# A change to a kernel

A Trainium2 kernel in raw Bass. Each change is traced through the code before it is run; then its result is given, and at the end why.

## The inputs

From the reference program:

~~~python
kernel_name = 'mk_adj_preln_d2_adj_r2_103d2d'
_drawn_inputs = setup_inputs
def setup_inputs(seed: int=0):
    np.random.seed(seed)
    _w = jnp.asarray
    def _rec_inputs():
        import jax
        import jax.numpy as jnp
        _gk = jax.random.key(seed)
        x = -0.000929 + 1 * jax.random.normal(jax.random.fold_in(_gk, 1), (4096, 128), jnp.float32)
        _w = (1.0 + jnp.arange(4096, dtype=jnp.float32)) ** (-0.5)
        _w = _w / _w.mean()
        _pij = jnp.clip(0.000976562 * _w[:, None] * _w[None, :], 0.0, 1.0)
        _a = jax.random.uniform(jax.random.fold_in(_gk, 2), (4096, 4096)) < _pij
        _a = jnp.logical_or(_a, jnp.eye(4096, dtype=bool))
        _af = _a.astype(jnp.float32)
        adj = _af
        return (x, adj)
    x, adj = _rec_inputs()
    def _L0_gnn_setup():
        import jax, jax.numpy as jnp
        import numpy as np
        N = 4096
        D = 128
        EDGE_P = 0.005
        key = jax.random.key(seed)
        kx, ka, kb = jax.random.split(key, 3)
        x = jax.random.normal(kx, (N, D), dtype=jnp.float32)
        adj = (jax.random.uniform(ka, (N, N)) < EDGE_P).astype(jnp.float32)
        adj = jnp.maximum(adj, jnp.eye(N, dtype=jnp.float32))
        beta = jax.random.uniform(kb, (1,), dtype=jnp.float32)
        return {'x': x, 'adj': adj, 'beta': beta}
    _L0_gnn_all = _L0_gnn_setup()
    _L0_gnn_in = {k: v for k, v in _L0_gnn_all.items() if k in ('beta',)}
    del _L0_gnn_all
    def _L1_gnn_setup():
        import jax, jax.numpy as jnp
        import numpy as np
        key = jax.random.key(seed)
        k1, k2, k3, k4 = jax.random.split(key, 4)
        n, in_dim, out_dim = (8192, 128, 128)
        h = jax.random.normal(k1, (n, in_dim), dtype=jnp.float32)
        adj = jax.random.uniform(k2, (n, n), dtype=jnp.float32)
        W_self = jax.random.normal(k3, (in_dim, out_dim), dtype=jnp.float32) * (1.0 / np.sqrt(in_dim))
        W_neigh = jax.random.normal(k4, (in_dim, out_dim), dtype=jnp.float32) * (1.0 / np.sqrt(in_dim))
        return {'h': h, 'adj': adj, 'W_self': W_self, 'W_neigh': W_neigh}
    _L1_gnn_all = _L1_gnn_setup()
    _L1_gnn_in = {k: v for k, v in _L1_gnn_all.items() if k in ('W_self', 'W_neigh')}
    del _L1_gnn_all
    return {'x': x, 'adj': adj, 'L0_gnn_beta': _L0_gnn_in['beta'], 'L1_gnn_W_self': _L1_gnn_in['W_self'], 'L1_gnn_W_neigh': _L1_gnn_in['W_neigh']}
def setup_inputs(seed=0):
    import zlib
    import numpy as np
    out = dict(_drawn_inputs(seed))
    spreads = {}
    factors = {}
    for name, (base, spread) in spreads.items():
        noise = np.random.default_rng([zlib.crc32(name.encode()), seed]).standard_normal(out[name].shape)
        drawn = base * np.exp(spread * noise) if base else spread * noise
        out[name] = jnp.asarray(drawn.astype(out[name].dtype))
    for name, factor in factors.items():
        out[name] = (out[name] * factor).astype(out[name].dtype)
    return out
~~~

## The kernel

This version passes the check below. Parts that the changes do not touch are left out, as marked.

~~~python
import concourse.bass as bass
from concourse import mybir
from contextlib import ExitStack
def gnn_program(nc, x_in, adj_in, beta_in, w_self_in, w_neigh_in, out):
    fp32, fp16, fp8 = mybir.dt.float32, mybir.dt.float16, mybir.dt.float8e4
    u8, i32 = mybir.dt.uint8, mybir.dt.int32
    ALU, ACT = mybir.AluOpType, mybir.ActivationFunctionType
    N, D = x_in.shape
    P = 128
    T = N // P
    ROWS = 512
    TPS = ROWS // P
    NS = N // ROWS
    PAIR, _, _ = pair_order(N)
    NP = len(PAIR)
    FAR = [k for k in range(NP) if PAIR[k][2]]
# ... lines 17 to 31 stand in the diff
    EPS = 1e-5
    EPS_COS = 1e-7
    PLAIN = 2.01
# ... lines 35 to 37 left out
    TW = 2 * D + 1
    XP = 4
    TX = T // XP
# ... lines 41 to 45 left out
    with ctx:
        def sb(name, shape, dt):
            return ctx.enter_context(nc.sbuf_tensor(name, shape, dt))
        def sem(name):
            return ctx.enter_context(nc.semaphore(name))
        adj_tb = sb("adj_t", [P, NS * T * ROWS], u8)
        x_sb = sb("x_sb", [P, T * AW], fp32)
        table = sb("table", [P, T * TW], fp16)
        unit_t = sb("unit_t", [P, 2 * N], fp16)
        stage = sb("stage", [P, 4 * TILE], fp32)
        word = sb("word", [P, 2 * TILE], fp32)
# ... lines 57 to 66 stand in the diff
        word16, near16, far16 = [b[:, :].bitcast(fp16) for b in (word, near, far)]
        room = [0] * NS
        def early(g, count):
            at = g * T * ROWS + 8 * ROWS + room[g]
            room[g] += 4 * count
            assert room[g] <= (T - 8) * ROWS
            return adj_t[:, at:at + 4 * count].bitcast(fp32)
# ... lines 74 to 84 left out
            return half[:, (a - lo) * D:(b - lo) * D]
        def by_tile(ap):
            return ap.rearrange("p (t d) -> p t d", d=D)
# ... lines 88 to 105 stand in the diff
        beta = small[:, 0:1]
        beta_s = small[:, 1:2]
        exp_scale = small[:, 2:3]
# ... lines 109 to 113 left out
        den_s = small[:, 16:20]
        rden = small[:, 20:24]
# ... lines 116 to 124 left out
        x_v3 = x_sb[:, :].rearrange("p (t a) -> p t a", a=AW)
        def x_row(t):
            return x_sb[:, t * AW:t * AW + D]
        def unit_hi(t, tiles):
            at = t // TPS * 2 * ROWS + t % TPS * P
            return unit_t[:, at:at + tiles * P]
        def unit_lo(t, tiles):
            at = t // TPS * 2 * ROWS + ROWS + t % TPS * P
            return unit_t[:, at:at + tiles * P]
        def h2_rows(a, b):
            return unit_t[:, :].bitcast(fp32)[:, a * D:b * D]
        def near_adj(k):
            s, p, _ = PAIR[k]
            at = (s * T + 2 * p) * ROWS
            return slice(at, at + TILE)
        def far_adj(k, flat):
            s, p, _ = PAIR[k]
            g = p * 2 // TPS
# ... lines 143 to 154 stand in the diff
            return table[:, t * TW + lo:t * TW + hi]
        tab_v = table[:, :].rearrange("p (t w) -> p t w", w=TW)
        def acc_bank(s, b):
            return (2 if s == NS - 1 else 0) + b
        def acc(s, t, lo=0, hi=D + 1):
            return ps[:, acc_bank(s, t // 2), (t % 2) * AW + lo:(t % 2) * AW + hi]
        FAR_ACC, TURN = 2, 3
        def far_acc(c, lo=0, hi=D + 1):
            return ps[:, FAR_ACC, c * AW + lo:c * AW + hi]
        def denominators(s):
            b = acc_bank(s, 0)
            return ps[:, b:b + 2, 0:2 * AW].rearrange("p b (h a) -> p b h a", h=2)[:, :, :, D]
        def two_rows(bank):
# ... lines 168 to 175 left out
        def half(buffer16, k, c, t, part, tiles=1):
# ... lines 177 to 179 left out
        HIGH, LOW = 1, 0
# ... lines 181 to 184 left out
        s_w = sem("weights_loaded")
# ... lines 186 to 209 left out
        s_adjd = sem("near_adj_ready")
        s_adjt_p = sem("far_adj_by_gpsimd")
        s_adjt_a = sem("far_adj_by_scalar")
        s_scores = sem("score_chunk_ready")
        s_exp = sem("exp_chunk_ready")
        s_elo = sem("word_chunk_ready")
# ... lines 216 to 220 left out
        s_spill = sem("far_rows_added")
        s_evac = sem("acc_bank_evacuated")
        s_var2 = sem("variance2_ready")
# ... lines 224 to 232 stand in the diff
        s_inv = sem("inverse_norms_loaded")
        s_inv_eps = sem("scaled_inverse_norms_ready")
# ... lines 235 to 245 stand in the diff
        def _(sp):
# ... lines 247 to 255 stand in the diff
                s = PAIR[k][0]
                if k >= 2:
                    sp.wait_ge(s_adjd, k - 1)
                sp.dma_start(stage[:, k % 2 * TILE:(k % 2 + 1) * TILE], adj_in[tile]).then_inc(s_near_in[k % 2], 16)
                tile += 1
                if PAIR[k][2]:
                    m = FAR_BEFORE[k]
                    if m >= 2:
                        sp.wait_ge(far_sem(m), m // 2)
                    sp.dma_start(stage[:, (2 + m % 2) * TILE:(3 + m % 2) * TILE], adj_in[tile]).then_inc(s_far_in[m % 2], 16)
                    tile += 1
# ... lines 267 to 282 stand in the diff
        def _(pool):
            pool.memset(c_scale, HS).then_inc(s_first, 1)
            pool.memset(c_minus, -1.0).then_inc(s_first, 1)
            pool.memset(neg_half, -0.5).then_inc(s_first, 1)
            pool.memset(ident, 0.0).then_inc(s_ident, 1)
            pool.memset(ones_w, 1.0).then_inc(s_ident, 1)
            pool.memset(no_edge[:, D:D + 1], N * TINY).then_inc(s_first, 1)
            pool.memset(tab_v[:, :, 2 * D:TW], 1.0).then_inc(s_first, 1)
            pool.wait_ge(s_ident, 2)
            pool.affine_select(out=ident, in_=ident, compare_op=ALU.not_equal, fill=1.0, base=0,
                               pattern=[[-1, P]], channel_multiplier=1).then_inc(s_ident, 1)
# ... lines 294 to 299 left out
            def inverse_std(i):
                part = slice(i * TX, (i + 1) * TX)
                pool.wait_ge(s_var, i + 1)
                pool.tensor_tensor(rstd[:, part], var_e[:, part], neg_half, ALU.pow).then_inc(s_rstd, 1)
            def inverse_norm(i):
                part = slice(i * TX, (i + 1) * TX)
                pool.wait_ge(s_norm2, i + 1)
                pool.tensor_tensor(rnorm[:, part], norm2_g[:, part], neg_half, ALU.pow).then_inc(s_rnorm, 1)
# ... lines 308 to 311 left out
            def convert(k):
                slot = k % 2
                pool.wait_ge(s_near_in[slot], (k // 2 + 1) * 16)
                pool.tensor_scalar(adj_tb[:, near_adj(k)], stage[:, slot * TILE:(slot + 1) * TILE], FP8_ONE, 0.0,
                                   ALU.mult, ALU.add).then_inc(s_adjd, 1)
            def mask_near(k):
                pool.wait_ge(s_elo, 2 * (k + 1))
                pool.wait_ge(s_adjd, k + 1)
                if k >= 2:
                    pool.wait_ge(s_pvd, k - 1)
                pool.tensor_tensor(ring(near, k), ring(word, k), adj_t[:, near_adj(k)], ALU.mult).then_inc(s_near, 1)
# ... lines 323 to 327 left out
            def convert_far(k):
                m = FAR_BEFORE[k]
                pool.wait_ge(s_far_in[0], (m // 2 + 1) * 16)
                if m == FAR_BEFORE[FIRST[2]]:
                    pool.wait_ge(s_tab, NS)
                    pool.wait_ge(s_mean, 1)
                pool.tensor_scalar(far_adj(k, adj_tb), stage[:, 2 * TILE:3 * TILE].rearrange("p (t c) -> p t c", t=TPS),
                                   FP8_ONE, 0.0, ALU.mult, ALU.add).then_inc(s_adjt_p, 1)
# ... lines 336 to 349 left out
            pool.tensor_scalar(small_norm[0:1, :], least_all[0:1, :], -PLAIN * HS * HS, None, ALU.is_gt
                               ).then_inc(s_flag, 1)
            inverse_norm(3)
            units(7)
# ... lines 354 to 364 stand in the diff
                pool.wait_ge(s_var2, TPS * (s + 1))
                if s >= 2:
                    pool.wait_ge(s_h2, (s - 1) * TPS)
                pool.tensor_scalar(var, mv2(s)[:, :, 1], 1.0, EPS, ALU.mult, ALU.add).then_inc(s_pool2, 1)
# ... lines 369 to 371 left out
                pool.tensor_tensor(var, var, c_scale, ALU.mult).then_inc(s_pool2, 1)
                pool.wait_ge(s_pool2, at + 3)
                pool.tensor_tensor(mean, mv2(s)[:, :, 0], var, ALU.mult).then_inc(s_pool2, 1)
                pool.wait_ge(s_pool2, at + 4)
                pool.tensor_tensor(mean, mean, c_minus, ALU.mult).then_inc(s_rs2, 1)
            for k in range(NP):
# ... lines 378 to 380 left out
                    low_parts(k // 2)
                if k + LEAD < NP:
                    convert(k + LEAD)
# ... lines 384 to 403 stand in the diff
            def unit_high(g):
                act.wait_ge(s_tp, g + 1)
                act.activation(unit_hi(g * TPS, TPS), ps[:, transpose_bank(g), :], ACT.Copy).then_inc(s_uhi, 1)
            for i in range(XP):
                act.wait_ge(s_scales, i + 1)
                for t in range(i * TX, (i + 1) * TX):
                    act.activation(h_rows(t, t + 1), x_row(t), ACT.Relu, bias=bias_h[:, t:t + 1], scale=scale_h[:, t:t + 1]
# ... lines 411 to 416 left out
            for t in range(3 * TPS, 4 * TPS):
                act.activation(u_rows(t, t + 1), h_rows(t, t + 1), ACT.Copy, scale=rnorm_s[:, t:t + 1]).then_inc(s_unit_a, 1)
            def table_high(g):
                a, b = g * TPS, (g + 1) * TPS
                act.activation(tab_v[:, a:b, D:2 * D], by_tile(h_rows(a, b)), ACT.Copy).then_inc(s_hh, 1)
            act.wait_ge(s_flag, 1)
            any_small = act.value_load(small_norm[0:1, :], min_val=0, max_val=1)
            def convert(k):
                m = FAR_BEFORE[k]
                act.wait_ge(s_far_in[1], (m // 2 + 1) * 16)
                if m == FAR_BEFORE[FIRST[2]] + 1:
                    act.wait_ge(s_tab, NS)
                    act.wait_ge(s_mean, 1)
                act.activation(far_adj(k, adj_tb), stage[:, 3 * TILE:4 * TILE].rearrange("p (t c) -> p t c", t=TPS),
                               ACT.Copy, scale=float(FP8_ONE)).then_inc(s_adjt_a, 1)
# ... lines 432 to 436 left out
            def exps(k, general):
# ... lines 438 to 443 left out
                for c in range(2):
# ... lines 445 to 447 left out
                    act.activation(half(word16, k, c, 0, HIGH, TPS), score(k, c), ACT.Exp, bias=exp_bias, scale=exp_scale)
                    act.activation(score(k, c), score(k, c), ACT.Exp, bias=exp_bias, scale=exp_scale).then_inc(s_exp, 1)
            def second_h(s, a=0, b=TPS):
                act.wait_ge(s_rs2, s + 1)
                for i in range(a, b):
# ... lines 453 to 462 stand in the diff
                    if k == 1:
                        unit_high(2)
                    if k % 2 == 0 and 3 <= k // 2 + 1 < NS:
                        unit_high(k // 2 + 1)
                    if k == 0 or k % 2 == 1 and (k + 1) // 2 < NS:
# ... lines 468 to 479 stand in the diff
                act.wait_ge(s_rnorm, XP)
                act.dma_start(inv_row.rearrange("(t p) -> p t", p=P), rnorm, allow_slow_non_contiguous=True
# ... lines 482 to 503 stand in the diff
            def then(ins):
                steps[0] += 1
                ins.then_inc(s_step, 1)
                dve.wait_ge(s_step, steps[0])
            mv_v = mv.rearrange("p (t c) -> p t c", c=2)
            no_edge_two = no_edge[:, 0:D + 1].unsqueeze(1).broadcast_to([P, 2, D + 1])
            def variances(i):
                dve.wait_ge(s_x[i], 16)
                for t in range(i * TX, (i + 1) * TX):
                    last = dve.bn_stats(stats[:, t * 6:(t + 1) * 6], x_row(t))
                then(last)
                for t in range(i * TX, (i + 1) * TX):
                    last = dve.bn_aggr(mv[:, t * 2:(t + 1) * 2], stats[:, t * 6:(t + 1) * 6])
                then(last)
                dve.tensor_scalar(var_e[:, i * TX:(i + 1) * TX], mv_v[:, i * TX:(i + 1) * TX, 1], EPS, None,
                                  ALU.add).then_inc(s_var, 1)
            def scales(i):
                part = slice(i * TX, (i + 1) * TX)
                dve.wait_ge(s_rstd, i + 1)
                then(dve.tensor_scalar(scale_h[:, part], rstd[:, part], HS, None, ALU.mult))
                dve.scalar_tensor_tensor(bias_h[:, part], mv_v[:, part, 0], -1.0, scale_h[:, part],
                                         ALU.mult, ALU.mult).then_inc(s_scales, 1)
            def norms(i):
                part = slice(i * TX, (i + 1) * TX)
                for t in range(i * TX, (i + 1) * TX):
                    dve.wait_ge(s_h, t + 1)
                    last = dve.tensor_tensor_reduce(
                        out=u_rows(t, t + 1), in0=h_rows(t, t + 1), in1=h_rows(t, t + 1),
                        scale=1.0, scalar=0.0, op0=ALU.mult, op1=ALU.add, accum_out=norm2[:, t:t + 1])
                then(last)
                dve.tensor_scalar(norm2_g[:, part], norm2[:, part], 1e-20, None, ALU.max).then_inc(s_norm2, 1)
            def units(g):
                dve.wait_ge(s_rnorm, g * TPS // TX + 1)
                for t in range(g * TPS, (g + 1) * TPS):
                    dve.tensor_scalar(u_rows(t, t + 1), h_rows(t, t + 1), rnorm[:, t:t + 1], HS,
                                      ALU.mult, ALU.mult).then_inc(s_unit, 1)
# ... lines 540 to 580 left out
            def new_rows(s):
# ... lines 582 to 584 left out
                for b in range(2):
                    rows = x_v3[:, s * TPS + 2 * b:s * TPS + 2 * b + 2, 0:D + 1]
                    total = two_rows(acc_bank(s, b))
                    last = dve.tensor_tensor(total, total, no_edge_two if s == 0 else rows, ALU.add)
# ... lines 589 to 592 left out
                for t in range(TPS):
                    ins = dve.scalar_tensor_tensor(x_row(s * TPS + t), acc(s, t, 0, D), rden[:, t:t + 1],
                                                   x_again[:, t * D:(t + 1) * D], ALU.mult, ALU.add)
                    if t % 2 == 1:
                        ins.then_inc(s_evac, 1)
            def row_stats(s):
                dve.wait_ge(s_evac, 2 * (s + 1))
                for t in range(TPS):
                    done = step_of(dve.bn_stats(stats2[:, 6 * t:6 * (t + 1)], x_row(s * TPS + t)))
                return done
            def row_moments(s, done):
                dve.wait_ge(s_step, done)
# ... lines 605 to 608 left out
            def scale_scores(k, c):
# ... lines 610 to 613 left out
                dve.tensor_scalar(f, f, inv_eps[:, 2 * p + c:2 * p + c + 1], 1.0, ALU.mult, ALU.add).then_inc(s_factor, 1)
# ... lines 615 to 619 left out
                dve.tensor_tensor(score(k, c), score(k, c), f, ALU.mult).then_inc(s_scaled, 1)
            def low_part(k, c):
                dve.wait_ge(s_exp, 2 * k + c + 1)
                dve.tensor_tensor(half(word16, k, c, 0, LOW, TPS), score(k, c), half(word16, k, c, 0, HIGH, TPS), ALU.subtract
                                  ).then_inc(s_elo, 1)
            def mask_far(k):
# ... lines 626 to 630 left out
                dve.tensor_tensor(
                    ring(far, m).rearrange("p (c t n) -> p c t n", c=2, t=TPS),
                    ps[:, TURN:TURN + 2, :].rearrange("p c (t n) -> p c t n", t=TPS),
                    far_adj(k, adj_t).rearrange("p t (c n) -> p c t n", c=2), ALU.mult).then_inc(s_far, 1)
            def spill(k):
                s, p, _ = PAIR[k]
                rows = x_v3[:, 2 * p:2 * p + 2, 0:D + 1]
                dve.wait_ge(s_pvt, FAR_BEFORE[k] + 1)
                if s == 0:
                    dve.tensor_tensor(rows, two_rows(FAR_ACC), no_edge_two, ALU.add).then_inc(s_spill, 1)
                else:
# ... lines 642 to 647 stand in the diff
                        scale_scores(k, 0)
                        scale_scores(k, 1)
                    low_part(k, 0)
                    low_part(k, 1)
                unit_low(2)
                for k in range(NP):
                    s, at = PAIR[k][0], k - FIRST[PAIR[k][0]]
                    if s >= 1 and at == 0:
                        new_rows(s - 1)
                    if s >= 1 and at == 1:
                        done = row_stats(s - 1)
                        if s == NS - 1:
                            row_moments(s - 1, done)
                    if s >= 1 and at == 2:
                        row_moments(s - 1, done)
                    if k + 2 < NP:
# ... lines 664 to 669 left out
                    if k + 1 < NP and PAIR[k + 1][2]:
                        mask_far(k + 1)
                    if k + 2 < NP:
# ... lines 673 to 678 stand in the diff
            began = steps[0]
            with dve.If(any_small < 1):
                attention(False)
            steps[0] = began
            with dve.If(any_small > 0):
                dve.wait_ge(s_rnorm, XP)
# ... lines 685 to 737 stand in the diff
            def ring_free(*item):
                at = AT[item]
                if at >= 3:
# ... lines 741 to 746 stand in the diff
                if g in (0, 7):
                    pe.wait_ge(s_unit_p, TPS if g == 0 else 2 * TPS)
                elif g == 3:
# ... lines 750 to 752 left out
                ring_free("unit", g)
                for t in range(TPS):
                    last = pe.transpose(ps[:, transpose_bank(g), t * P:(t + 1) * P], u_rows(g * TPS + t, g * TPS + t + 1), ident)
                last.then_inc(s_tp, 1)
            def score_product(k, c, i):
# ... lines 758 to 762 left out
                j = unit_lo(2 * p + c, 1) if i == 0 else unit_hi(2 * p + c, 1)
                rows = unit_lo(s * TPS, TPS) if i == 1 else unit_hi(s * TPS, TPS)
                ins = pe.matmul(score(k, c), j, rows, start=i == 0, stop=i == 2)
                if i == 2:
                    ins.then_inc(s_scores, 1)
            def turn(k, c, t):
                m = FAR_BEFORE[k]
                if c == 0 and t == 0 and m >= 1:
                    pe.wait_ge(s_far, m)
                if t == 0:
                    pe.wait_ge(s_elo, 2 * k + c + 1)
# ... lines 774 to 779 stand in the diff
                        score_product(k, c, i)
            def turns(k):
                for c in range(2):
                    for t in range(TPS):
                        turn(k, c, t)
            def attend_far(k):
# ... lines 786 to 790 left out
                for c in range(2):
                    for t in range(TPS):
                        rows = s * TPS + t
                        high, low = half(far16, m, c, t, HIGH), half(far16, m, c, t, LOW)
                        pe.matmul(far_acc(c), high, tab(rows, D, TW), start=c == 0 and t == 0, stop=False,
                                  skip_group_check=True)
                        pe.matmul(far_acc(c, 0, D), high, tab(rows, 0, D), start=False, stop=False, skip_group_check=True)
                        last = pe.matmul(far_acc(c), low, tab(rows, D, TW), start=False, stop=t == TPS - 1,
                                         skip_group_check=True)
                last.then_inc(s_pvt, 1)
            def attend_near(k):
# ... lines 802 to 805 left out
                if first and s == NS - 1:
                    pe.wait_ge(s_spill, NT)
                    pe.wait_ge(s_far, NT)
                elif first and s >= 1:
                    pe.wait_ge(s_evac, 2 * s)
                pe.wait_ge(s_near, k + 1)
                for c in range(2):
                    for t in range(TPS):
                        rows = 2 * p + c
                        high, low = half(near16, k, c, t, HIGH), half(near16, k, c, t, LOW)
                        pe.matmul(acc(s, t), high, tab(rows, D, TW), start=first and c == 0 and t % 2 == 0, stop=False,
                                  skip_group_check=True)
                        pe.matmul(acc(s, t, 0, D), high, tab(rows, 0, D), start=False, stop=False, skip_group_check=True)
                        last = pe.matmul(acc(s, t), low, tab(rows, D, TW), start=False, stop=end and c == 1,
                                         skip_group_check=True)
                last.then_inc(s_pvd, 1)
            def sum_of_h(a, b):
                for t in range(a, b):
                    pe.wait_ge(s_h, t + 1)
                    last = pe.matmul(ps[:, 1, 0:D], ones_w, h_rows(t, t + 1), start=t == 0, stop=t == T - 1)
                if b == T:
                    last.then_inc(s_hsum, 1)
# ... lines 828 to 836 left out
            pe.wait_ge(s_mean, 1)
            for k in range(NP):
                if k + 2 < NP:
# ... lines 840 to 845 stand in the diff
                    attend_near(k)
                if k + 1 < NP and PAIR[k + 1][2]:
# ... lines 848 to 964 stand in the diff
    for s in range(steps):
        own, later = [2 * s, 2 * s + 1], [*range(2 * s + 2, pairs)]
        at = 0 if s == 0 else min(2, len(later) - 1) if later else 0
        mine = own + later if s == 0 or not later else later[:at] + own[:1] + later[at:at + 1] + own[1:] + later[at + 1:]
        order += [(s, p, p // 2 > s) for p in mine]
    return order, steps, pairs
def packed(adj):
# ... lines 972 to 977 left out
    tiles = []
    for s, p, both in order:
# ... lines 980 to 1000 left out
~~~

## The check

Each version is built for the chip and then run in the instruction-level simulator with its race detector on. The run must end, and the outputs must be finite and agree with the reference within bounds. A version can fail by a data race, a semaphore race, a deadlock, NaN or inf, wrong values, a read of memory that it has not written, or a refusal by the build. The simulator fills memory that was never written with NaN and refuses most reads of bytes that still belong to an earlier tile.

## Change 1, to the kernel above

~~~diff
--- before.py
+++ after.py
@@ -17,15 +17,24 @@
     NT = len(FAR)
     FAR_BEFORE = [sum(m < k for m in FAR) for k in range(NP + 1)]
     FIRST = [min(k for k in range(NP) if PAIR[k][0] == s) for s in range(NS)] + [NP]
+    EARLY = NS - 3
     RING = [("unit", 0), ("unit", 1), ("score", 0, 0), ("score", 0, 1), ("score", 1, 0), ("score", 1, 1), ("unit", 2)]
     for k in range(2, NP):
         RING += [("score", k, 0), ("score", k, 1)]
         if k % 2 == 0 and 3 <= k // 2 + 1 < NS:
             RING += [("unit", k // 2 + 1)]
+        for g in range(EARLY):
+            at = k - 2 - (FIRST[g + 1] + 8)
+            if at == 0:
+                RING += [("h2", g)]
+            if at in (1, 2):
+                RING += [("product", g, at - 1)]
+    RING += [("product", EARLY - 1, 1)]
     AT = {item: i for i, item in enumerate(RING)}
     TILE = 2 * ROWS
     AW = 130
     WS = 32.0
+    TS = 16.0
     HS = 256.0
     E_BITS = 14
     LN2 = 0.6931471805599453
@@ -57,10 +66,10 @@
         near = sb("near", [P, 2 * TILE], fp32)
         far = sb("far", [P, 2 * TILE], fp32)
         x_again = sb("x_again", [P, ROWS], fp32)
+        w_parts = sb("w_parts", [P, 4 * D], fp16)
         ident = sb("ident", [P, P], fp32)[:, :]
         inv_eps = sb("inv_eps", [P, T], fp32)[:, :]
         small = sb("small", [P, 92], fp32)
-        spare = sb("spare", [P, 512], fp32)
         no_edge = sb("no_edge", [P, AW], fp32)
         ps = ctx.enter_context(nc.psum_tensor("ps", [P, 8, 512], fp32))
         adj_t = adj_tb[:, :].bitcast(fp8)
@@ -88,18 +97,8 @@
         neg_half = small[:, 32:40]
         c_scale = small[:, 40:44]
         c_minus = small[:, 44:48]
-        room2 = [0]
-        def late(count, dt):
-            size = count * (2 if dt == fp16 else 4) // 4
-            ap = stage[:, room2[0]:room2[0] + size]
-            room2[0] += size
-            return ap if dt == fp32 else ap.bitcast(dt)
-        w_in = late(2 * D, fp32)
-        w_hi, w_lo = late(2 * D, fp16), late(2 * D, fp16)
-        ident2 = late(P, fp16)
-        neigh = late(ROWS, fp32)
-        neigh_p = late(2 * ROWS, fp16)
-        parts_t = late(4 * ROWS, fp16)
+        w_in = x_again[:, 0:2 * D]
+        w_hi, w_lo = w_parts[:, 0:2 * D], w_parts[:, 2 * D:4 * D]
         least = small[:, 9:10]
         least_all = small[:, 10:11]
         small_norm = small[:, 11:12].bitcast(i32)
@@ -143,12 +142,19 @@
             at = (g * T + s * TPS) * ROWS
             block = flat[:, at:at + TPS * ROWS].rearrange("p (t c) -> p t c", c=ROWS)
             return block[:, :, (p * 2 % TPS) * P:(p * 2 % TPS + 2) * P]
-        def agg_bank(g):
-            return 4 * ((g + 1) % 2)
-        def post_bank(g):
-            return agg_bank(g) if g < NS - 1 else agg_bank(g + 1)
-        def out_bank(g, t):
-            return post_bank(g) + (3 if g == NS - 1 and t == TPS - 1 else 2)
+        def agg_bank(g, t):
+            return t // 2 * 4 + g % 2 * 2 + t % 2
+        def counts(g):
+            halves = ps[:, :, :].rearrange("p (a b c) w -> p a b c w", a=2, b=2)
+            return halves[:, :, g % 2, :, 2 * D]
+        def late_bank(i):
+            return 6 + i % 2
+        def h2_bank(s):
+            return 5 + AT["h2", s] % 3 if s < EARLY else late_bank(3 * (s - EARLY))
+        def product_bank(s, i):
+            return 5 + AT["product", s, i] % 3 if s < EARLY else late_bank(3 * (s - EARLY) + 1 + i)
+        def products_of(s, i, which):
+            return ps[:, product_bank(s, i), :].rearrange("p (t w d) -> p t w d", t=2, w=2)[:, :, which, :]
         def transpose_bank(g):
             return 5 + AT["unit", g] % 3
         def tab(t, lo=0, hi=TW):
@@ -224,9 +230,13 @@
         s_pool2 = sem("pool_step2")
         s_rs2 = sem("scales2_ready")
         s_h2 = sem("h2_ready")
+        s_h2_t = sem("h2_transposed")
+        s_h2_hi = sem("h2_high_ready")
+        s_h2_lo = sem("h2_low_ready")
+        s_prod = sem("h2_multiplied")
         s_hh2 = sem("table2_high_ready")
+        s_own = sem("own_product_added")
         s_tab2 = sem("table2_ready")
-        s_ident2 = sem("ident2_ready")
         s_least = sem("least_norm_ready")
         s_flag = sem("small_norm_known")
         s_inv_stored = sem("inverse_norms_stored")
@@ -235,11 +245,7 @@
         s_factor = sem("factor_step")
         s_scaled = sem("score_chunk_scaled")
         s_agg = sem("agg_ready")
-        s_neigh = sem("neigh_ready")
         s_wsplit = sem("weights_split")
-        s_post_t = sem("post_transposed")
-        s_post_c = sem("post_copied")
-        s_post_m = sem("post_multiplied")
         s_res = sem("result_ready")
         block = ctx.enter_context(nc.Block())
         @block.sync
@@ -247,9 +253,13 @@
             sp.dma_start(beta, beta_in.partition_broadcast(P)).then_inc(s_beta, 16)
             for i in range(XP):
                 sp.dma_start(x_v3[:, TX * i:TX * (i + 1), 0:D], x_v[:, TX * i:TX * (i + 1), :]).then_inc(s_x[i], 16)
+            sp.dma_start(w_in[:, 0:D], w_neigh_in).then_inc(s_w, 16)
+            sp.dma_start(w_in[:, D:2 * D], w_self_in).then_inc(s_w, 16)
             def load_x_again(s):
                 if s >= 1:
                     sp.wait_ge(s_evac, 2 * s)
+                else:
+                    sp.wait_ge(s_wsplit, 1)
                 sp.dma_start(by_tile(x_again[:, :]), x_v[:, s * TPS:(s + 1) * TPS, :]).then_inc(s_xr, 16)
             tile = 0
             for k in range(NP):
@@ -267,16 +277,11 @@
                 for again in range(NS):
                     if k == min(FIRST[again] + 8, NP - 1):
                         load_x_again(again)
-            sp.wait_ge(s_adjd, NP)
-            sp.wait_ge(s_adjt_p, NT // 2)
-            sp.wait_ge(s_adjt_a, NT // 2)
-            sp.dma_start(w_in[:, 0:D], w_neigh_in).then_inc(s_w, 16)
-            sp.dma_start(w_in[:, D:2 * D], w_self_in).then_inc(s_w, 16)
             for g in range(NS - 1):
                 sp.wait_ge(s_res, g + 1)
                 sp.dma_start(out_v[:, g * TPS:(g + 1) * TPS, :], x_v3[:, g * TPS:(g + 1) * TPS, 0:D]).then_inc(s_out, 16)
             for a, b in ((T - TPS, T - 1), (T - 1, T)):
-                sp.wait_ge(s_res, NS + 1 + b - (T - 1))
+                sp.wait_ge(s_res, NS - 1 + b - (T - TPS))
                 sp.dma_start(out_v[:, a:b, :], x_v3[:, a:b, 0:D]).then_inc(s_out, 16)
             sp.wait_ge(s_out, 16 * (NS + 1))
         @block.gpsimd
@@ -354,11 +359,6 @@
             convert(1)
             convert(2)
             convert_far(2)
-            def second_low(g):
-                a, b = g * TPS, (g + 1) * TPS
-                pool.wait_ge(s_hh2, g + 1)
-                pool.tensor_tensor(tab_v[:, a:b, 0:D], by_tile(h2_rows(a, b)), tab_v[:, a:b, D:2 * D], ALU.subtract
-                                   ).then_inc(s_tab2, 1)
             def scales_of_x2(s):
                 var, mean = var2(s), mean2(s)
                 at = s * 4
@@ -384,20 +384,10 @@
                     if PAIR[k + LEAD][2] and FAR_BEFORE[k + LEAD] % 2 == 0:
                         convert_far(k + LEAD)
                 for done in range(NS - 2):
-                    if k == FIRST[done + 1] + 4:
+                    if k == FIRST[done + 1] + 3:
                         scales_of_x2(done)
-                    if k == FIRST[done + 1] + 8:
-                        second_low(done)
-            second_low(5)
             scales_of_x2(6)
             scales_of_x2(7)
-            second_low(6)
-            second_low(7)
-            pool.wait_ge(s_adjt_a, NT // 2)
-            pool.memset(ident2, 0.0).then_inc(s_ident2, 1)
-            pool.wait_ge(s_ident2, 1)
-            pool.affine_select(out=ident2, in_=ident2, compare_op=ALU.not_equal, fill=1.0, base=0,
-                               pattern=[[-1, P]], channel_multiplier=1).then_inc(s_ident2, 1)
         @block.scalar
         def _(act):
             act.preload_act_table(ACT.Exp)
@@ -453,10 +443,13 @@
                     t = s * TPS + i
                     act.activation(h2_rows(t, t + 1), x_row(t), ACT.Relu, bias=mean2(s)[:, i:i + 1], scale=var2(s)[:, i:i + 1]
                                    ).then_inc(s_h2, 1)
-            def second_high(s):
-                a, b = s * TPS, (s + 1) * TPS
-                act.wait_ge(s_h2, b)
-                act.activation(tab_v[:, a:b, D:2 * D], by_tile(h2_rows(a, b)), ACT.Copy).then_inc(s_hh2, 1)
+            def h2_high(s):
+                act.wait_ge(s_h2_t, s + 1)
+                act.activation(unit_hi(s * TPS, TPS), ps[:, h2_bank(s), :], ACT.Copy).then_inc(s_h2_hi, 1)
+            def second_high(s, i):
+                a = s * TPS + 2 * i
+                act.wait_ge(s_prod, 2 * s + i + 1)
+                act.activation(tab_v[:, a:a + 2, D:2 * D], products_of(s, i, 0), ACT.Copy, scale=TS / (HS * WS)).then_inc(s_hh2, 1)
             def all_exps(general):
                 for k in range(NP):
                     exps(k, general)
@@ -468,12 +461,18 @@
                         table_high((k + 1) // 2)
                     if k + 2 < NP and PAIR[k + 2][2] and FAR_BEFORE[k + 2] % 2 == 1:
                         convert(k + 2)
-                    for s in range(NS - 3):
-                        if k == FIRST[s + 1] + 6:
+                    for s in range(EARLY):
+                        at = k - (FIRST[s + 1] + 6)
+                        if at == 0:
                             second_h(s, 0, 2)
-                        if k == FIRST[s + 1] + 7:
+                        if at == 1:
                             second_h(s, 2, TPS)
-                            second_high(s)
+                        if at == 4:
+                            h2_high(s)
+                        if at == 5:
+                            second_high(s, 0)
+                        if at == 6:
+                            second_high(s, 1)
             with act.If(any_small < 1):
                 all_exps(False)
             with act.If(any_small > 0):
@@ -482,22 +481,19 @@
                               ).then_inc(s_inv_stored, 16)
                 act.wait_ge(s_inv_stored, 16)
                 all_exps(True)
-            for s in range(5, NS):
-                second_h(s)
-                second_high(s)
-            for g in range(NS):
-                b0 = post_bank(g)
-                if g >= 1:
-                    act.wait_ge(s_post_m, g)
-                for i in range(2 if g < NS - 1 else 1):
-                    act.wait_ge(s_post_t, 2 * g + i + 1)
-                    act.activation(parts_t[:, i * 2 * ROWS:(i + 1) * 2 * ROWS], ps[:, b0 + i, :].bitcast(fp16), ACT.Copy
-                                   ).then_inc(s_post_c, 1)
-            for i, own in enumerate((slice(0, 2 * P), slice(2 * P, 3 * P), slice(3 * P, 4 * P))):
-                act.wait_ge(s_post_t, 2 * NS + i)
-                act.activation(parts_t[:, 2 * ROWS:4 * ROWS].rearrange("p (a c) -> p a c", a=2)[:, :, own],
-                               ps[:, post_bank(NS - 1) + 1, :].bitcast(fp16).rearrange("p (a c) -> p a c", a=2)[:, :, own],
-                               ACT.Copy).then_inc(s_post_c, 1)
+            second_high(EARLY - 1, 1)
+            second_h(5)
+            h2_high(5)
+            second_h(6)
+            second_high(5, 0)
+            second_high(5, 1)
+            h2_high(6)
+            second_high(6, 0)
+            second_high(6, 1)
+            second_h(7)
+            h2_high(7)
+            second_high(7, 0)
+            second_high(7, 1)
         @block.vector
         def _(dve):
             steps = [0]
@@ -642,6 +638,22 @@
                     if k == FIRST[s]:
                         dve.wait_ge(s_spill, FAR_BEFORE[k])
                     dve.tensor_tensor(rows, two_rows(FAR_ACC), rows, ALU.add).then_inc(s_spill, 1)
+            def split_weights():
+                dve.wait_ge(s_w, 32)
+                then(dve.tensor_scalar(w_hi, w_in, WS, None, ALU.mult))
+                dve.scalar_tensor_tensor(w_lo, w_in, WS, w_hi, ALU.mult, ALU.subtract).then_inc(s_wsplit, 1)
+            def h2_low(s):
+                dve.wait_ge(s_h2_hi, s + 1)
+                dve.tensor_tensor(unit_lo(s * TPS, TPS), ps[:, h2_bank(s), :], unit_hi(s * TPS, TPS), ALU.subtract
+                                  ).then_inc(s_h2_lo, 1)
+            def second_rows(s, i):
+                a = s * TPS + 2 * i
+                rows = x_v3[:, a:a + 2, 0:D]
+                dve.wait_ge(s_prod, 2 * s + i + 1)
+                dve.scalar_tensor_tensor(rows, products_of(s, i, 1), 1.0 / (HS * WS), rows, ALU.mult, ALU.add).then_inc(s_own, 1)
+                dve.wait_ge(s_hh2, 2 * s + i + 1)
+                dve.scalar_tensor_tensor(tab_v[:, a:a + 2, 0:D], products_of(s, i, 0), TS / (HS * WS),
+                                         tab_v[:, a:a + 2, D:2 * D], ALU.mult, ALU.subtract).then_inc(s_tab2, 1)
             def attention(general):
                 for k in range(2):
                     if general:
@@ -673,6 +685,14 @@
                         low_part(k + 2, 1)
                     if k % 2 == 0 and 3 <= k // 2 + 2 < NS:
                         unit_low(k // 2 + 2)
+                    if k == 4:
+                        split_weights()
+                    for g in range(EARLY):
+                        after = k - (FIRST[g + 1] + 8)
+                        if after == 0:
+                            h2_low(g)
+                        if after in (1, 2):
+                            second_rows(g, after - 1)
                 new_rows(NS - 1)
                 done = row_stats(NS - 1)
                 row_moments(NS - 1, done)
@@ -685,53 +705,32 @@
                 dve.tensor_scalar(inv_eps[:, 0:T], rnorm, EPS_COS * HS * HS, None, ALU.mult).then_inc(s_inv_eps, 1)
                 dve.wait_ge(s_inv_eps, 1)
                 attention(True)
-            dve.wait_ge(s_w, 32)
-            then(dve.tensor_scalar(w_hi, w_in, WS, None, ALU.mult))
-            dve.scalar_tensor_tensor(w_lo, w_in, WS, w_hi, ALU.mult, ALU.subtract).then_inc(s_wsplit, 1)
-            def result(g, cols, products):
-                dve.wait_ge(s_post_m, products)
-                bank = out_bank(g, cols.start // D)
-                rows = x_v3[:, g * TPS + cols.start // D:g * TPS + cols.stop // D, 0:D]
-                dve.scalar_tensor_tensor(rows, ps[:, bank, cols].rearrange("p (t d) -> p t d", d=D), 1.0 / (HS * WS), rows,
-                                         ALU.mult, ALU.add).then_inc(s_res, 1)
+            for s in range(EARLY, NS):
+                h2_low(s)
+                second_rows(s, 0)
+                second_rows(s, 1)
+            def add_aggregate(g, t, part):
+                dve.wait_ge(s_own, 2 * (g + 1))
+                row = x_row(g * TPS + t)
+                cols = slice(part * D, (part + 1) * D)
+                return dve.scalar_tensor_tensor(row, ps[:, agg_bank(g, t), cols], rden[:, t:t + 1], row, ALU.mult, ALU.add)
             for g in range(NS - 1):
-                b0 = agg_bank(g)
                 dve.wait_ge(s_agg, g + 1)
-                then(dve.tensor_scalar(den_s, ps[:, b0:b0 + 4, 2 * D], 1.0, None, ALU.max))
+                then(dve.tensor_scalar(den_s.rearrange("p (a c) -> p a c", a=2), counts(g), 1.0, TS, ALU.max, ALU.mult))
                 then(dve.reciprocal(rden, den_s))
                 for t in range(TPS):
-                    last = dve.tensor_scalar(neigh[:, t * D:(t + 1) * D], ps[:, b0 + t, 0:D], rden[:, t:t + 1], None,
-                                             ALU.mult)
+                    last = add_aggregate(g, t, 0)
                 then(last)
                 for t in range(TPS):
-                    last = dve.scalar_tensor_tensor(neigh[:, t * D:(t + 1) * D], ps[:, b0 + t, D:2 * D],
-                                                    rden[:, t:t + 1], neigh[:, t * D:(t + 1) * D], ALU.mult, ALU.add)
-                then(last)
-                then(dve.tensor_copy(neigh_p[:, 0:ROWS], neigh))
-                dve.tensor_tensor(neigh_p[:, ROWS:2 * ROWS], neigh, neigh_p[:, 0:ROWS], ALU.subtract
-                                  ).then_inc(s_neigh, 1)
-                if g < NS - 2:
-                    result(g, slice(0, ROWS), g + 1)
+                    last = add_aggregate(g, t, 1)
+                last.then_inc(s_res, 1)
             g = NS - 1
             for t in range(TPS):
-                own, low = slice(t * D, (t + 1) * D), slice(ROWS + t * D, ROWS + (t + 1) * D)
-                bank = agg_bank(g) + t
                 dve.wait_ge(s_agg, g + t + 1)
-                then(dve.tensor_scalar(den_s[:, t:t + 1], ps[:, bank, 2 * D:TW], 1.0, None, ALU.max))
+                then(dve.tensor_scalar(den_s[:, t:t + 1], ps[:, agg_bank(g, t), 2 * D:TW], 1.0, TS, ALU.max, ALU.mult))
                 then(dve.reciprocal(rden[:, t:t + 1], den_s[:, t:t + 1]))
-                then(dve.tensor_scalar(neigh[:, own], ps[:, bank, 0:D], rden[:, t:t + 1], None, ALU.mult))
-                then(dve.scalar_tensor_tensor(neigh[:, own], ps[:, bank, D:2 * D], rden[:, t:t + 1], neigh[:, own],
-                                              ALU.mult, ALU.add))
-                if t == 0:
-                    dve.wait_ge(s_post_t, 2 * g)
-                then(dve.tensor_copy(neigh_p[:, own], neigh[:, own]))
-                dve.tensor_tensor(neigh_p[:, low], neigh[:, own], neigh_p[:, own], ALU.subtract).then_inc(s_neigh, 1)
-                if t == 1:
-                    result(g - 1, slice(0, ROWS), g)
-                if t == 2:
-                    result(g, slice(0, 2 * D), g + 1)
-            result(g, slice(2 * D, 3 * D), g + 2)
-            result(g, slice(3 * D, 4 * D), g + 3)
+                then(add_aggregate(g, t, 0))
+                add_aggregate(g, t, 1).then_inc(s_res, 1)
         @block.tensor
         def _(pe):
             pe.wait_ge(s_ident, 3)
@@ -741,6 +740,10 @@
                     last = RING[at - 3]
                     if last[0] == "unit":
                         pe.wait_ge(s_ulo, last[1] + 1)
+                    elif last[0] == "h2":
+                        pe.wait_ge(s_h2_lo, last[1] + 1)
+                    elif last[0] == "product":
+                        pe.wait_ge(s_tab2, 2 * last[1] + last[2] + 1)
                     else:
                         pe.wait_ge(s_elo, 2 * last[1] + last[2] + 1)
             def unit_transpose(g):
@@ -774,6 +777,40 @@
                 ins = pe.transpose(turned(k, c)[:, t * P:(t + 1) * P], ring(word, k, c, 1)[:, t * P:(t + 1) * P], ident)
                 if c == 1 and t == TPS - 1:
                     ins.then_inc(s_turn, 1)
+            def late_free(i):
+                pe.wait_ge(s_elo, 2 * NP)
+                pe.wait_ge(s_h2_lo, EARLY)
+                pe.wait_ge(s_tab2, 2 * EARLY)
+                if i >= 2:
+                    before = i - 2
+                    if before % 3 == 0:
+                        pe.wait_ge(s_h2_lo, EARLY + before // 3 + 1)
+                    else:
+                        pe.wait_ge(s_tab2, 2 * EARLY + before // 3 * 2 + before % 3)
+            def h2_transposes(s):
+                pe.wait_ge(s_h2, TPS * (s + 1))
+                if s < EARLY:
+                    ring_free("h2", s)
+                else:
+                    late_free(3 * (s - EARLY))
+                for t in range(TPS):
+                    last = pe.transpose(ps[:, h2_bank(s), t * P:(t + 1) * P], h2_rows(s * TPS + t, s * TPS + t + 1), ident)
+                last.then_inc(s_h2_t, 1)
+            def h2_products(s, i):
+                if s < EARLY:
+                    ring_free("product", s, i)
+                else:
+                    late_free(3 * (s - EARLY) + 1 + i)
+                if s == 0 and i == 0:
+                    pe.wait_ge(s_wsplit, 1)
+                pe.wait_ge(s_h2_lo, s + 1)
+                for t in range(2):
+                    tile = s * TPS + 2 * i + t
+                    to = ps[:, product_bank(s, i), t * 2 * D:(t + 1) * 2 * D]
+                    pe.matmul(to, unit_lo(tile, 1), w_hi, start=t == 0, stop=False, skip_group_check=True)
+                    pe.matmul(to, unit_hi(tile, 1), w_lo, start=False, stop=False, skip_group_check=True)
+                    last = pe.matmul(to, unit_hi(tile, 1), w_hi, start=False, stop=True, skip_group_check=True)
+                last.then_inc(s_prod, 1)
             def scores(k):
                 for c in range(2):
                     for i in range(3):
@@ -840,6 +877,12 @@
                     scores(k + 2)
                     if k % 2 == 0 and 3 <= k // 2 + 2 < NS:
                         unit_transpose(k // 2 + 2)
+                for g in range(EARLY):
+                    after = k - (FIRST[g + 1] + 8)
+                    if after == 0:
+                        h2_transposes(g)
+                    if after in (1, 2):
+                        h2_products(g, after - 1)
                 if PAIR[k][2]:
                     attend_far(k)
                 else:
@@ -848,117 +891,52 @@
                     turns(k + 1)
                 if PAIR[k][2]:
                     attend_near(k)
-            def transpose_parts(g, which, tiles):
-                dst = ps[:, post_bank(g) + which, :].bitcast(fp16)
-                for part in range(2):
-                    for t in tiles:
-                        if which == 1:
-                            src = neigh_p[:, part * ROWS + t * D:part * ROWS + (t + 1) * D]
-                        else:
-                            src = tab(g * TPS + t, D - part * D, 2 * D - part * D)
-                        at = part * ROWS + t * P
-                        last = pe.transpose(dst[:, at:at + P], src, ident2)
-                last.then_inc(s_post_t, 1)
-            def multiply_parts(g, which, tiles):
-                w = slice(D - which * D, 2 * D - which * D)
-                for t in tiles:
-                    at = which * 2 * ROWS + t * P
-                    high, low = parts_t[:, at:at + P], parts_t[:, at + ROWS:at + ROWS + P]
-                    for i, (a, b) in enumerate(((low, w_hi), (high, w_lo), (high, w_hi))):
-                        new_bank = t == 0 or out_bank(g, t) != out_bank(g, t - 1)
-                        last = pe.matmul(ps[:, out_bank(g, t), t * P:(t + 1) * P], a, b[:, w],
-                                         start=(which == 0 and new_bank and i == 0), stop=(which == 1 and i == 2),
-                                         skip_group_check=True)
-                if which == 1:
-                    last.then_inc(s_post_m, 1)
             ALL = range(TPS)
             pe.wait_ge(s_adjd, NP)
             pe.wait_ge(s_adjt_p, NT // 2)
             pe.wait_ge(s_adjt_a, NT // 2)
             def aggregate(g, t, b):
                 at = (g * T + b) * ROWS + t * P
-                return pe.matmul(ps[:, agg_bank(g) + t, 0:TW], adj_t[:, at:at + P], tab(b), start=(b == 0),
+                return pe.matmul(ps[:, agg_bank(g, t), 0:TW], adj_t[:, at:at + P], tab(b), start=(b == 0),
                                  stop=(b == T - 1))
-            def table_rows(b):
-                if b % TPS == 0:
-                    pe.wait_ge(s_tab2, b // TPS + 1)
-            def post_transposes(g):
-                pe.wait_ge(s_neigh, g + 1)
-                transpose_parts(g, 0, ALL)
-                transpose_parts(g, 1, ALL)
-            def post_products(g):
-                pe.wait_ge(s_post_c, 2 * (g + 1))
-                multiply_parts(g, 0, ALL)
-                multiply_parts(g, 1, ALL)
-            for b in range(T - TPS):
-                table_rows(b)
-                for t in ALL:
-                    aggregate(0, t, b)
+            def first_group(a, b):
+                for chunk in range(a, b):
+                    if chunk % 2 == 0:
+                        pe.wait_ge(s_tab2, chunk // 2 + 1)
+                    for t in ALL:
+                        last = aggregate(0, t, chunk)
+                return last
+            pe.wait_ge(s_elo, 2 * NP)
+            pe.wait_ge(s_evac, 2 * (NS - 1))
+            pe.wait_ge(s_tab2, 2 * EARLY)
+            first_group(0, 8)
+            h2_transposes(5)
+            first_group(8, 12)
+            h2_products(5, 0)
+            h2_products(5, 1)
+            h2_transposes(6)
+            first_group(12, 16)
+            h2_products(6, 0)
+            h2_products(6, 1)
+            h2_transposes(7)
+            first_group(16, 24)
+            h2_products(7, 0)
+            h2_products(7, 1)
+            first_group(24, T).then_inc(s_agg, 1)
             pe.wait_ge(s_evac, 2 * NS)
-            for b in range(2 * TPS):
-                for t in ALL:
-                    aggregate(1, t, b)
-            for b in range(T - TPS, T):
-                table_rows(b)
-                for t in ALL:
-                    last = aggregate(0, t, b)
-            last.then_inc(s_agg, 1)
-            for b in range(2 * TPS, T):
-                for t in ALL:
-                    last = aggregate(1, t, b)
-                if b == T * 5 // 8:
-                    pe.wait_ge(s_ident2, 2)
-                    pe.wait_ge(s_wsplit, 1)
-                    post_transposes(0)
-                if b == T * 7 // 8:
-                    post_products(0)
-            last.then_inc(s_agg, 1)
-            for g in range(2, NS - 1):
-                pe.wait_ge(s_res, g - 1)
+            for g in range(1, NS - 1):
+                if g >= 2:
+                    pe.wait_ge(s_res, g - 1)
                 for b in range(T):
                     for t in ALL:
                         last = aggregate(g, t, b)
-                    if b == T // 4:
-                        post_transposes(g - 1)
-                    if b == T // 2:
-                        post_products(g - 1)
                 last.then_inc(s_agg, 1)
             g = NS - 1
             pe.wait_ge(s_res, g - 1)
             for t in ALL:
                 for b in range(T):
                     last = aggregate(g, t, b)
-                    if t == 1 and b == T // 4:
-                        pe.wait_ge(s_neigh, g)
-                        transpose_parts(g - 1, 0, ALL)
-                        transpose_parts(g - 1, 1, ALL)
-                    if t == 2 and b == T // 8:
-                        pe.wait_ge(s_post_c, 2 * g)
-                        multiply_parts(g - 1, 0, ALL)
-                        multiply_parts(g - 1, 1, ALL)
-                        transpose_parts(g, 0, ALL)
-                    if t == 2 and b == T * 3 // 4:
-                        pe.wait_ge(s_neigh, g + 2)
-                        transpose_parts(g, 1, [0, 1])
-                    if t == 2 and b == T - 1:
-                        pe.wait_ge(s_res, g)
-                        pe.wait_ge(s_post_c, 2 * g + 1)
-                        multiply_parts(g, 0, ALL)
-                    if t == 3 and b == T // 4:
-                        pe.wait_ge(s_post_c, 2 * g + 2)
-                        multiply_parts(g, 1, [0, 1])
-                    if t == 3 and b == T * 5 // 8:
-                        pe.wait_ge(s_neigh, g + 3)
-                        transpose_parts(g, 1, [2])
-                    if t == 3 and b == T - 2:
-                        pe.wait_ge(s_post_c, 2 * g + 3)
-                        pe.wait_ge(s_res, g + 1)
-                        multiply_parts(g, 1, [2])
                 last.then_inc(s_agg, 1)
-            pe.wait_ge(s_neigh, g + 4)
-            transpose_parts(g, 1, [3])
-            pe.wait_ge(s_post_c, 2 * g + 4)
-            multiply_parts(g, 1, [3])
 def pair_order(n):
     steps, pairs = n // 512, n // 256
     order = []
~~~

### Trace

1. The diff, hunk by hunk.
 - `EARLY`, new `RING` items and `TS` are added.
 - `w_parts` is added and `spare` removed. `w_in` moves into `x_again`.
 - `agg_bank`, `counts`, `late_bank`, `h2_bank`, `product_bank` and `products_of` set PSUM banks.
 - Semaphores `s_h2_t`, `s_h2_hi`, `s_h2_lo`, `s_prod` and `s_own` are added; the post ones go.
 - SP loads the weights ahead of the tile loop, and `load_x_again(0)` waits on `s_wsplit`. The result waits are renumbered.
 - Pool drops `second_low` and `ident2`; its scales come one trip earlier.
 - ACT gets `h2_high` and two-part `second_high`.
 - DVE gets `split_weights`, `h2_low`, `second_rows` and `add_aggregate`.
 - PE gets `h2_transposes`, `h2_products`, `late_free` and `first_group`.

2. Constants. NS=8, T=32, NP=16+14+...+2=72, FIRST=[0,16,30,42,52,60,66,70,72], NT=56, EARLY=5. Early h2 work sits at k=24, 38, 50, 60, 68 (plus 1 and 2). RING adds them at k-2 of those values. For g=4, `product 4,1` would need k=72, so the trailing `RING +=` supplies it. PE issues scores(70), h2 4, scores(71), product 4,0, product 4,1. The order equals RING.

3. Does the ring deadlock at its first use? Ring: s26c0, s26c1, h2_0, s27c0, s27c1, p00, s28c0, s28c1, p01. h2_0 waits for s25c1. p00 waits for h2_0's `s_h2_lo` 1. DVE issues that at k=24, after low_part(26), and needs ACT's h2_high after exps(26), whose scores PE issued before the transposes. p01 waits `s_tab2` 1, which DVE gives at k=25 after low_part(27) once ACT has run `second_high(0,0)` at k=27. The h2 rows come from ACT at k=22 and 23, with `s_rs2` from Pool at k=19 and `s_var2` from DVE at k=18. No cycle.

4. Last early group: DVE at k=70 waits `s_hh2` 10, which ACT issues after leaving its `If`. ACT needs only exps(71) and `s_prod` 10. PE issues that product before attend_near(70), waiting on s71c0's `s_elo`, from DVE k=69. DVE k=69 waits on second_high(4,0) after exps(71), which does not need k=70. It closes.

5. Weights. Both weight DMAs are issued ahead of everything in the tile loop. `dve.wait_ge(s_w, 32)` is the full total of two DMAs. `then` orders w_hi before w_lo reads it. SP overwrites `x_again` only after `s_wsplit`. Can SP at k=8 starve DVE at k=4? Tiles through k=8 are already issued, and DVE k=4 needs mask_far(5) and low_part(6) only. PE waits `s_wsplit` before its first product. SBUF shrinks by 1 KiB per partition. A use of `spare` in omitted lines cannot be judged.

6. Aliasing in `unit_t`. Group s is 1024 fp16 columns, the same bytes as h2_rows(s). ACT writes unit_hi after `s_h2_t`, once the transposes have read h2; DVE writes unit_lo after `s_h2_hi`. Products wait `s_h2_lo`. Scores of later steps use groups at or above their own s, so group s is retired.

7. The table. Group s rows are last read by attention in step s. ACT and DVE writes follow `s_prod`, on matmuls issued after those reads; the Trainium skill's TensorE page says matmuls complete in program order. Column 2D stays 1.0. The low part waits `s_hh2` 2s+i+1.

8. Product flags. `start=t == 0` occurs on the first matmul of a bank. The t=1 tile's columns then have clear bits and overwrite before adding. Two tiles times 256 columns fill 512 fp32, one bank. The w column order is neigh then self, matching `which` 0 and 1.

9. `x_row` accesses. ACT's second_h reads x before `s_h2`, then come PE, `s_prod` and DVE's own-product write. DVE's earlier write is covered by `s_evac` in row_stats. The aggregate reads after `s_own` 2(g+1).

10. Late banks. Indices 0..8 use banks 6,7,6,7,6,7,6,7,6. `late_free(3)` asks `s_tab2` 11, `late_free(5)` asks `s_h2_lo` 7, `late_free(6)` asks 13. Each names the index two earlier. Group 0 uses 0,1,4,5: acc 6 is freed by `s_evac` 14, bank 4 by `s_far` NT, bank 5 by `s_elo` 144 and `s_tab2` 10. Step 7's acc banks 2,3 are untouched until `s_evac` 16, and 6,7 are free by `s_tab2` 16.

11. Late deadlock. h2_transposes(5) needs `s_h2` 24, from second_h(5), rs2 6 and Pool k=69. ACT then waits prod 11 after second_h(6); PE issues it after chunk 11, which asks only `s_tab2` 6. second_h(7) follows second_high(6,1), whose product PE issues before h2_transposes(7). first_group(16,24) asks up to 12, already given by group 5. Chunk 30 asks 16, after products(7,1). No wait goes backwards.

12. Aggregate. `counts(g)` picks banks 4a+2(g%2)+c, matching `agg_bank`. The denominator is max(count,1)·16 and the table carries 16/(HS·WS) times the product, so scale cancels. PE reuses banks of g-2 after `s_res` g-1. `s_agg` reaches 7+t+1 for the last group. `s_res` ends at 11; SP waits 10 and 11, and `s_out` totals 9·16.

13. Read against read: after `s_prod`, ACT reads `products_of(s, i, 0)` while DVE first reads `products_of(s, i, 1)` in the same bank. Nothing orders these two reads. The Trainium skill's PSUM page says the chip raises a collision for two engines in one bank and quadrant, reads included. The bytes are disjoint and neither access writes, so this is no data dependence. Whether the race detector counts bank reads is not settled by any printed line. The exposure is real.

14. Forecast. Rings, counts, scales and buffer lifetimes close. The one open item is the pair of concurrent ACT and DVE reads in each product bank; all writes there are fenced. A pass is more likely than not, with a bank conflict as the main alternative.

Verdict before the run: it passes the check (chance of passing: 64 in 100).

### Result

The version failed with a data race.

~~~text
PsumBankConflict: PSUM bank conflict (core 0): DVE READ(ps) and the earlier Activation READ(ps) both use PSUM bank 7, partitions 0-31, and nothing orders them: the earlier instruction is Activation instruction #183 and engine DVE is only synchronized with Activation instructions through #181.
Prior Instruction I-1314 : ACT Activation wait:S[h2_multiplied]>=1 out=[dt.float16@table_set+128:[[8224, 128], [257, 2], [1, 128]]] in=[dt.float32@ps_set+3584:[[4096, 128], [256, 2], [1, 128]], 0, 0.001953125, 0] func=ActivationFunctionType.Copy  update:S[table2_high_ready]++1
Current Instruction I-3283 : DVE TensorScalarPtr wait:S[h2_multiplied]>=1 out=[dt.float32@x_sb_set:[[4160, 128], [130, 2], [1, 128]]] in=[dt.float32@ps_set+3712:[[4096, 128], [256, 2], [1, 128]], 0.0001220703125, dt.float32@x_sb_set:[[4160, 128], [130, 2], [1, 128]]] op0=AluOpType.mult reverse0=False op1=AluOpType.add reverse1=False apply_transpose=False is_tensor_scalar_addr=False is_scalar_tensor_tensor=True is_tensor_tensor_scan=False negate_second_output=False  update:S[own_product_added]++1
~~~

## Trying a fix

Step 13 found this pair: Activation #183, `second_high`, and DVE's `s_own` instruction both read PSUM bank 7 after only `s_prod`. DVE's `s_hh2` wait must precede its first product read. Moving it inside `second_rows` covers all sixteen product banks, without delaying ACT.

~~~diff
--- before.py
+++ after.py
@@ -651,6 +651,6 @@
                 rows = x_v3[:, a:a + 2, 0:D]
                 dve.wait_ge(s_prod, 2 * s + i + 1)
+                dve.wait_ge(s_hh2, 2 * s + i + 1)
                 dve.scalar_tensor_tensor(rows, products_of(s, i, 1), 1.0 / (HS * WS), rows, ALU.mult, ALU.add).then_inc(s_own, 1)
-                dve.wait_ge(s_hh2, 2 * s + i + 1)
                 dve.scalar_tensor_tensor(tab_v[:, a:a + 2, 0:D], products_of(s, i, 0), TS / (HS * WS),
                                          tab_v[:, a:a + 2, D:2 * D], ALU.mult, ALU.subtract).then_inc(s_tab2, 1)
~~~

ACT raises `s_hh2` when its bank read completes, so both DVE reads now follow it; `s_tab2` still releases the bank after them. No count changes. DVE already reached that wait one instruction later, and only DVE waits on `s_own`, so no new wait cycle arises. `h2_low` already waits on `s_h2_hi`. The remaining risk is a second fault in the later aggregate or the values, which the first stop hid. Chance of passing: 85 in 100.

The patched version passed the check.

The run confirms that moving DVE's wait on `s_hh2` ahead of its first product read clears the check; it was not run on a chip. This cures the fault. It gives up the overlap of DVE's own-product add with ACT's read of the same bank, the overlap that was the fault. "All sixteen product banks" is false: the change makes sixteen products, which take turns in banks 5, 6 and 7.

## Why change 1 failed

The deciding rule is in the Trainium skill's PSUM page: two engines may not use one bank and quadrant at once, reads included. On a chip, that page measured error 1004 and wrong data when a ScalarE read and a VectorE read overlapped.

Before the change, ACT copied the transposed parts out of `post_bank(g)` and the bank after it, while DVE's `result` read the products from `out_bank`, a different bank.

The trace in hindsight. Step 13 found the pair and quoted the skill's rule that reads collide. It then leaned on disjoint bytes and on no printed line settling the checker's view. The check's text indeed does not mention bank conflicts, but the rule already made the unordered pair a fault on the chip. Step 14 nevertheless forecast a pass; the patched version passed only once that pair was ordered. Step 5's "only" is also false: in DVE's trip `k == 4`, `unit_low(k // 2 + 2)` runs before `split_weights()` too; the patched run shows that no deadlock follows.

To carry over. When a change packs two results into one PSUM bank for two engines to read, check that one reader's first access waits on the other's completion; a shared wait on the producer and disjoint columns do not order them.
